# A change to a kernel

A Trainium2 kernel in raw Bass. Each change is traced through the code before it is run; then its result is given, and at the end why.

## The inputs

The reference program's inputs, by name, type and shape:

~~~text
x: float32 [16, 64, 512]
ctx_4096: float32 [16, 64, 512]
itok_BxS2_0_2047: int32 [16, 64]
L0_xattn_Wq: float32 [512, 512]
L0_xattn_Wk: float32 [512, 128]
L0_xattn_Wv: float32 [512, 128]
L0_xattn_Wo: float32 [512, 512]
L0_ffn_A_w: float32 [512, 512]
L0_ffn_B_w: float32 [512, 512]
L0_ffn_Wq_w: float32 [16, 512]
L0_ffn_keys: float32 [64, 16]
~~~

## The kernel

This version passes the check below. Parts that the changes do not touch are left out, as marked.

~~~python
import numpy as np
import concourse.bass as bass
from concourse import mybir
from contextlib import ExitStack
F32 = mybir.dt.float32
F32R = mybir.dt.float32r
I32 = mybir.dt.int32
ALU = mybir.AluOpType
ACT = mybir.ActivationFunctionType
AX = mybir.AxisListType
P = 128
BATCH = 64
D = 512
DK = D // P
HD = 16
KVH = 8
REP = 4
RAW = 3
XN = 6
PAIRS = KVH // 2
# ... lines 21 to 23 left out
KV = KVH * HD
# ... lines 25 to 28 left out
AM = E + D
HALF = AM // 2
Z0 = HALF - E
TOKENS = 1024
T = TOKENS // P
J = HD // 2
EPS = 1e-5
# ... lines 36 to 42 stand in the diff
PI_A = float(np.round(TWO_PI * 2 ** 8) / 2 ** 8)
PI_B = float(np.round((TWO_PI - PI_A) * 2 ** 20) / 2 ** 20)
PI_C = float(np.float32(TWO_PI - PI_A - PI_B))
PI_LOW = float(np.nextafter(np.float32(np.pi), np.float32(0)))
def build(nc, x, cT, pos, wq, wkv, wo, aT, router, bT, out):
    ctx = ExitStack()
    with ctx:
# ... lines 50 to 55 left out
        x_sb = sb("x_sb", [P, XN, D])
        cT_in = sb("cT_in", [P, 2, DK, P])
        wq_sb = sb("wq_sb", [P, DK, D])
        wkv_sb = sb("wkv_sb", [P, DK, 2 * KV])
        pos_sb = sb("pos_sb", [P, T], I32)
        wq_hi, wq_lo = sb("wq_hi", [P, DK, D], F32R), sb("wq_lo", [P, DK, D], F32R)
        wkv_hi, wkv_lo = sb("wkv_hi", [P, DK, 2 * KV], F32R), sb("wkv_lo", [P, DK, 2 * KV], F32R)
        wo_hi, wo_lo = sb("wo_hi", [P, REP, D], F32R), sb("wo_lo", [P, REP, D], F32R)
        am_hi, am_lo = sb("am_hi", [P, DK, AM], F32R), sb("am_lo", [P, DK, AM], F32R)
        b_hi, b_lo = sb("b_hi", [P, DK, D], F32R), sb("b_lo", [P, DK, D], F32R)
        am_sb = sb("am_sb", [P, DK, AM])
        late = sb("late", [P, REP, D])
        wo_sb, x2, z_sb, zg = late[:], late[:, 0:2, :], late[:, 2, :], late[:, 3, :]
        b_sb = sb("b_sb", [P, DK, D])
# ... lines 70 to 88 left out
        xh = sb("xh", [P, D])
        xT_raw = sb("xT_raw", [P, DK, P])
        xT_hi, xT_lo = sb("xT_hi", [P, DK, P], F32R), sb("xT_lo", [P, DK, P], F32R)
        cT_hi, cT_lo = sb("cT_hi", [P, DK, P], F32R), sb("cT_lo", [P, DK, P], F32R)
        q_a, q_b, q_r = sb("q_a", [P, D]), sb("q_b", [P, D]), sb("q_r", [P, D])
        k_a, k_b, k_r = sb("k_a", [P, KV]), sb("k_b", [P, KV]), sb("k_r", [P, KV])
# ... lines 95 to 101 left out
        neg_top = sb("neg_top", [P, 2, 2, KVH])
        m_split = sb("m_split", [P, 2, PAIRS, 2, 2 * KVH], F32R)
# ... lines 104 to 108 left out
        oT_hi = sb("oT_hi", [P, REP, 2, BATCH], F32R)
        oT_lo = sb("oT_lo", [P, REP, 2, BATCH], F32R)
        x2_sum, x2_mean = sb("x2_sum", [P, 1]), sb("x2_mean", [P, 1])
        x2_c = sb("x2_c", [P, D])
        bn2, mv2, ve2, rstd2 = sb("bn2", [P, 6]), sb("mv2", [P, 2]), sb("ve2", [P, 1]), sb("rstd2", [P, 1])
        x2T_hi, x2T_lo = sb("x2T_hi", [P, DK, P], F32R), sb("x2T_lo", [P, DK, P], F32R)
# ... lines 115 to 119 left out
        res = sb("res", [P, D])
        ps_s = pb("ps_s", [P, 4, D])
        ps_w0, ps_w1 = pb("ps_w0", [P, D]), pb("ps_w1", [P, D])
        ps_t0, ps_t1 = pb("ps_t0", [P, D]), pb("ps_t1", [P, D])
# ... lines 124 to 142 stand in the diff
        ld_x = [sem(f"ld_x{t}") for t in range(T)]
        ld_c = [sem(f"ld_c{t}") for t in range(T)]
        ld_wq = [sem(f"ld_wq{k}") for k in range(DK)]
# ... lines 146 to 150 left out
        wq_h, wq_l, wkv_h, wkv_l = sem("wq_h"), sem("wq_l"), sem("wkv_h"), sem("wkv_l")
        wo_h, wo_l, am_h, am_l, b_h, b_l = (sem(n) for n in ("wo_h", "wo_l", "am_h", "am_l", "b_h", "b_l"))
        route_ps, route_ok = sem("route_ps"), sem("route_ok")
        stat1, rstd1_ok, shift1_ok = sem("stat1"), sem("rstd1_ok"), sem("shift1_ok")
        xh_ok, xhT_ps = sem("xh_ok"), sem("xhT_ps")
        x_raw_ok, x_hi_ok, x_lo_ok = sem("x_raw_ok"), sem("x_hi_ok"), sem("x_lo_ok")
        c_hi_ok, c_lo_ok = sem("c_hi_ok"), sem("c_lo_ok")
        kv_ps, q_ps = sem("kv_ps"), sem("q_ps")
        k_rot, v_st_ok = sem("k_rot"), sem("v_st_ok")
        q_rot, q_r_ok = sem("q_rot"), sem("q_r_ok")
        kT_ps, kT_hi_ok, kT_lo_ok = sem("kT_ps"), sem("kT_hi_ok"), sem("kT_lo_ok")
        qT_ps, qT_hi_ok, qT_lo_ok = sem("qT_ps"), sem("qT_hi_ok"), sem("qT_lo_ok")
        k_bd_ok, v_bd_ok = sem("k_bd_ok"), sem("v_bd_ok")
        s_ps, max_ok, m_hi_ok, m_lo_ok = sem("s_ps"), sem("max_ok"), sem("m_hi_ok"), sem("m_lo_ok")
        m_ps, mT_ok, sT_ps, exp_ok = sem("m_ps"), sem("mT_ok"), sem("sT_ps"), sem("exp_ok")
        o_ps, o_step, o_ok = sem("o_ps"), sem("o_step"), sem("o_ok")
        oT_hi_ok, oT_lo_ok = sem("oT_hi_ok"), sem("oT_lo_ok")
        y_ps, x2_ok, mean2_ok, x2_c_ok = sem("y_ps"), sem("x2_ok"), sem("mean2_ok"), sem("x2_c_ok")
        stat2, rstd2_ok = sem("stat2"), sem("rstd2_ok")
        x2T_ps, x2T_hi_ok, x2T_lo_ok = sem("x2T_ps"), sem("x2T_hi_ok"), sem("x2T_lo_ok")
        z_ps, s_ok, z_ok = sem("z_ps"), sem("s_ok"), sem("z_ok")
        top_step, e_ok, zg_ok = sem("top_step"), sem("e_ok"), sem("zg_ok")
        zT_ps, zT_hi_ok, zT_lo_ok = sem("zT_ps"), sem("zT_hi_ok"), sem("zT_lo_ok")
        up_ps, res_ok, stored = sem("up_ps"), sem("res_ok"), sem("stored")
        block = ctx.enter_context(nc.Block())
        @block.sync
        def _(sp):
# ... lines 178 to 214 left out
            for half in range(2):
                cols = slice(D // 2 * half, D // 2 * (half + 1))
# ... lines 217 to 220 left out
        def _(pool):
            def split_lo(lo, raw, hi, high, low, k):
                pool.wait_ge(high, k + 1)
                pool.tensor_tensor(lo[:, k, :], raw[:, k, :], hi[:, k, :].bitcast(F32),
                                   ALU.subtract).then_inc(low, 1)
# ... lines 226 to 234 left out
            def c_low(t):
                pool.wait_ge(c_hi_ok, t - RAW + 1)
# ... lines 237 to 240 left out
            def rotated_q(t):
                pool.wait_ge(q_rot, 2 * t + 2)
                pool.wait_ge(qT_ps, t)
                pool.tensor_tensor(q_r[:].rearrange("p (r k d) -> p k r d", r=REP, k=KVH),
                                   q_a[:].rearrange("p (k r d) -> p k r d", r=REP, k=KVH),
                                   q_b[:].rearrange("p (k r d) -> p k r d", r=REP, k=KVH),
                                   ALU.add).then_inc(q_r_ok, 1)
            def k_blocks(t, n):
                bd, kT, ok = ((k_bd_hi, kT_hi, kT_hi_ok), (k_bd_lo, kT_lo, kT_lo_ok))[n]
# ... lines 250 to 252 left out
                pool.tensor_tensor(
                    bd[:, t % 2],
                    kT[:].bitcast(F32).rearrange("p (b q) -> p b q", b=2).unsqueeze(2)
# ... lines 256 to 261 stand in the diff
                                   oT_hi[:].bitcast(F32), ALU.subtract).then_inc(oT_lo_ok, 1)
            def deviation2(t):
                pool.wait_ge(stat2, 3 * t + 3)
                if t >= 1:
                    pool.wait_ge(top_step, STEPS * t)
                    pool.wait_ge(e_ok, t)
                pool.tensor_tensor(rstd2[:], ve2[:], neg_half[:], ALU.pow).then_inc(rstd2_ok, 1)
            def gated(t):
                pool.wait_ge(top_step, STEPS * t + STEPS)
                pool.wait_ge(z_ok, 2 * t + 2)
                if t >= 1:
                    pool.wait_ge(zT_ps, t)
                pool.tensor_tensor(zg.rearrange("p (e r) -> p e r", r=RANK),
                                   z_sb.rearrange("p (e r) -> p e r", r=RANK),
                                   gate[:].unsqueeze(2).broadcast_to([P, E, RANK]),
                                   ALU.mult).then_inc(zg_ok, 1)
# ... lines 278 to 287 left out
            pool.affine_select(out=head_mask[:], in_=head_mask[:], compare_op=ALU.is_ge, fill=0.0, base=0,
                               pattern=[[-HD, KVH]], channel_multiplier=1).then_inc(mask_step, 1)
            pool.memset(v_bd[:], 1.0).then_inc(v_ones, 1)
            pool.wait_ge(mask_step, 3)
            pool.affine_select(out=head_mask[:], in_=head_mask[:], compare_op=ALU.is_ge, fill=0.0, base=HD - 1,
                               pattern=[[HD, KVH]], channel_multiplier=-1).then_inc(mask_step, 1)
# ... lines 294 to 301 left out
            def first():
# ... lines 303 to 314 left out
                for k in range(REP - 1):
                    split_lo(wo_lo, wo_sb, wo_hi, wo_h, wo_l, k)
                rotated_q(1)
            def second():
                k_blocks(1, 0)
                k_blocks(1, 1)
                split_lo(wo_lo, wo_sb, wo_hi, wo_h, wo_l, 3)
                deviation1(3)
                split_lo(am_lo, am_sb, am_hi, am_h, am_l, 0)
# ... lines 324 to 354 stand in the diff
                deviation2(m)
                o_low(l)
                gated(m)
                deviation2(l)
# ... lines 359 to 364 left out
        def _(act):
            act.dma_start(pos_sb[:], pos).then_inc(ld_pos, 16)
            act.dma_start(cT_in[:, 0], cT[0]).then_inc(ld_c[0], 16)
            def split_hi(hi, raw, high, k):
                act.activation(hi[:, k, :], raw[:, k, :], ACT.Copy).then_inc(high, 1)
            def c_high(t):
                act.wait_ge(ld_c[t], 16)
                if t > RAW:
                    act.wait_ge(kv_ps, t)
                    act.wait_ge(c_lo_ok, t - RAW)
                act.activation(cT_hi[:], cT_in[:, t % 2], ACT.Copy).then_inc(c_hi_ok, 1)
            def normalise(t):
                act.wait_ge(shift1_ok, t)
                act.wait_ge(xhT_ps, t)
                act.activation(xh[:], x_sb[:, t % XN, :], ACT.Identity, scale=rstd1[:], bias=shift1[:]).then_inc(xh_ok, 1)
            def x_high(t):
                act.wait_ge(xhT_ps, t + 1)
# ... lines 382 to 385 left out
            def values_out(t):
                act.wait_ge(kv_ps, t + 1)
                if t < RAW:
                    act.wait_ge(k_rot, 3 * t + 2)
                if t >= 1:
                    act.wait_ge(v_bd_ok, 4 * t)
                act.activation(v_st[:], ps_w1[:, KV:2 * KV], ACT.Copy).then_inc(v_st_ok, 1)
            def value_blocks(t):
# ... lines 394 to 398 left out
                for b in range(2):
                    for h in range(2):
                        act.activation(
# ... lines 402 to 404 left out
                            ACT.Copy).then_inc(v_bd_ok, 1)
            def k_high(t):
                act.wait_ge(kT_ps, t + 1)
                if t >= 1:
                    act.wait_ge(k_bd_ok, 2 * t)
                act.activation(kT_hi[:], kT_bank(t), ACT.Copy).then_inc(kT_hi_ok, 1)
            def q_high(t):
                act.wait_ge(qT_ps, t + 1)
                if t >= 2:
                    act.wait_ge(sT_ps, t - 1)
# ... lines 415 to 420 stand in the diff
                    act.wait_ge(sT_ps, t)
                act.activation(mT[:], mT_bank(t).rearrange("p (r q) -> p r q", r=2), ACT.Copy)\
                   .then_inc(mT_ok, 1)
            def exps(t, c):
                act.wait_ge(sT_ps, t + 1)
                if t >= 1:
                    act.wait_ge(o_ps, t)
                act.activation(eT[:, c].rearrange("p b n -> p (b n)"), ps_s[:, c, :], ACT.Exp)\
                   .then_inc(exp_ok, 1)
            def o_high(t):
                act.wait_ge(o_ok, t + 1)
                if t >= 1:
                    act.wait_ge(y_ps, t)
                    act.wait_ge(oT_lo_ok, t)
                act.activation(oT_hi[:], o_n[:].rearrange("p (b r q) -> p r b q", b=2, r=REP), ACT.Copy)\
                   .then_inc(oT_hi_ok, 1)
            def x2_centre(t):
                act.wait_ge(mean2_ok, t + 1)
                if t >= 1:
                    act.wait_ge(x2T_ps, t)
                act.activation(x2_c[:], x2_of(t), ACT.Identity, bias=x2_mean[:]).then_inc(x2_c_ok, 1)
# ... lines 442 to 449 stand in the diff
                if t >= 1:
                    act.wait_ge(top_step, STEPS * t)
                    act.wait_ge(zg_ok, t)
                act.activation(s_sb[:], z_bank(t, 0)[:, 0:E], ACT.Copy).then_inc(s_ok, 1)
            def z_first(t):
                act.activation(z_sb[:, 0:Z0], z_bank(t, 0)[:, E:HALF], ACT.Copy).then_inc(z_ok, 1)
            def z_second(t):
                act.wait_ge(z_ps, 2 * t + 2)
                act.activation(z_sb[:, Z0:D], z_bank(t, 1), ACT.Copy).then_inc(z_ok, 1)
            def expert_exps(t):
                act.wait_ge(s_ok, t + 1)
                act.wait_ge(rstd2_ok, t + 1)
                act.wait_ge(top_step, STEPS * t + 3)
                act.activation(e_sb[:], s_sb[:], ACT.Exp, scale=rstd2[:], bias=neg_max[:]).then_inc(e_ok, 1)
            def z_high(t):
                act.wait_ge(zT_ps, t + 1)
                if t >= 1:
                    act.wait_ge(up_ps, t)
                act.activation(zT_hi[:], ps_t1[:].rearrange("p (k q) -> p k q", k=DK), ACT.Copy)\
                   .then_inc(zT_hi_ok, 1)
            def x_raw(t):
                act.wait_ge(xhT_ps, t + 1)
                if t >= 1:
                    act.wait_ge(q_ps, t)
                act.activation(xT_raw[:], xhT_bank(t)[:].rearrange("p (k q) -> p k q", k=DK), ACT.Copy)\
                   .then_inc(x_raw_ok, 1)
            def first():
# ... lines 477 to 491 stand in the diff
                values_out(0)
                act.activation(preload[:, 1:2], half_pi[:], ACT.Exp)
                k_high(0)
                normalise(1)
                for k in range(2, DK):
                    act.wait_ge(ld_wq[k], 16)
                    split_hi(wq_hi, wq_sb, wq_h, k)
                x_raw(1)
                q_high(0)
# ... lines 501 to 515 left out
            def second():
# ... lines 517 to 529 left out
                o_high(0)
                act.wait_ge(ld_b, 16)
                for k in range(DK):
                    split_hi(b_hi, b_sb, b_h, k)
                m_out(1)
# ... lines 535 to 554 stand in the diff
                value_blocks(p)
                m_out(n)
                x2_centre(i)
# ... lines 558 to 584 stand in the diff
                expert_exps(l)
                z_high(l)
            first()
# ... lines 588 to 592 left out
        def _(dve):
            def split_lo(lo, raw, hi, high, low, k):
                dve.wait_ge(high, k + 1)
                dve.tensor_tensor(lo[:, k, :], raw[:, k, :], hi[:, k, :].bitcast(F32), ALU.subtract)\
                   .then_inc(low, 1)
            def statistics1(t):
                dve.wait_ge(ld_x[t], 16)
                dve.bn_stats(bn1[:], x_sb[:, t % XN, :]).then_inc(stat1, 1)
# ... lines 601 to 608 left out
            def x_low(t):
                dve.wait_ge(x_hi_ok, t - RAW + 1)
                dve.tensor_tensor(xT_lo[:], xhT_bank(t)[:].rearrange("p (k q) -> p k q", k=DK),
                                  xT_hi[:].bitcast(F32), ALU.subtract).then_inc(x_lo_ok, 1)
            def table(at, t, n):
                return cs[:, t, at:at + HD].rearrange("p (s j) -> p s j", s=2).unsqueeze(1)\
                    .broadcast_to([P, n, 2, J])
            def rotate_k(t):
# ... lines 617 to 627 stand in the diff
                dve.tensor_tensor(k_r[:], k_a[:], k_b[:], ALU.add).then_inc(k_rot, 1)
            def k_low(t):
                dve.wait_ge(kT_hi_ok, t + 1)
                if t >= 1:
                    dve.wait_ge(k_bd_ok, 2 * t)
                dve.tensor_tensor(kT_lo[:], kT_bank(t), kT_hi[:].bitcast(F32), ALU.subtract)\
                   .then_inc(kT_lo_ok, 1)
            def rotate_q(t):
                H = REP * KVH
# ... lines 637 to 640 left out
                dve.tensor_tensor(q_a[:].rearrange("p (h s j) -> p h s j", h=H, s=2), w,
                                  table(0, t, H), ALU.mult).then_inc(q_rot, 1)
                dve.tensor_tensor(q_b[:].rearrange("p (h s j) -> p h s j", h=H, s=2), w[:, :, ::-1, :],
                                  table(HD, t, H), ALU.mult).then_inc(q_rot, 1)
            def q_low(t):
                dve.wait_ge(qT_hi_ok, t + 1)
                dve.tensor_tensor(qT_lo[:, t % 2].rearrange("p b r q -> p r b q"),
                                  ps_t0[:].rearrange("p (r b q) -> p r b q", r=REP, b=2),
                                  qT_hi[:, t % 2].bitcast(F32).rearrange("p b r q -> p r b q"),
                                  ALU.subtract).then_inc(qT_lo_ok, 1)
            def top(t, b):
                dve.wait_ge(s_ps, 2 * t + b + 1)
                if t >= 1 and b == 0:
                    dve.wait_ge(m_lo_ok, t)
                for half in range(2):
                    dve.tensor_reduce(neg_top[:, :, b, HALF_H * half:HALF_H * (half + 1)],
# ... lines 657 to 670 stand in the diff
                dve.wait_ge(o_ps, t + 1)
                dve.transpose(o_s[:].rearrange("p h u g d -> p (h u g d)"),
                              ps_o.rearrange("p h n -> p (h n)")).then_inc(o_step, 1)
                meanwhile()
                dve.wait_ge(o_step, n + 1)
                for h in range(2):
                    mm = dve.reciprocal(inv[:, h, :], o_s[:, h, :, 1 - h, 0])
                mm.then_inc(o_step, 1)
                dve.wait_ge(o_step, n + 2)
                for h in range(2):
                    mm = dve.tensor_tensor(o_t[:, :, h, :], o_s[:, h, :, h, :],
                                           inv[:, h, :].unsqueeze(2).broadcast_to([P, HD, HD]), ALU.mult)
                mm.then_inc(o_step, 1)
                dve.wait_ge(o_step, n + 3)
                if t >= 1:
                    dve.wait_ge(oT_lo_ok, t)
# ... lines 687 to 700 stand in the diff
                    dve.wait_ge(x2_c_ok, t)
                dve.tensor_scalar_mul(x2_mean[:], x2_sum[:], -1.0 / D).then_inc(mean2_ok, 1)
            def statistics2(t):
                dve.wait_ge(x2_ok, t + 1)
                dve.bn_stats(bn2[:], x2_of(t)).then_inc(stat2, 1)
                dve.wait_ge(stat2, 3 * t + 1)
                dve.bn_aggr(mv2[:], bn2[:]).then_inc(stat2, 1)
                dve.wait_ge(stat2, 3 * t + 2)
                if t >= 1:
# ... lines 710 to 718 stand in the diff
                dve.memset(e_top[:, 0:1], 0.0).then_inc(top_step, 1)
                dve.max(top_a[:], s_sb[:]).then_inc(top_step, 1)
                dve.wait_ge(rstd2_ok, t + 1)
                dve.wait_ge(top_step, n + 2)
                dve.tensor_scalar(neg_max[:], top_a[:, 0:1], rstd2[:], -1.0, ALU.mult, ALU.mult)\
# ... lines 724 to 745 left out
            def gated_last():
                t = T - 1
                dve.wait_ge(top_step, STEPS * t + STEPS)
                dve.wait_ge(zT_ps, t)
                for half, part in enumerate((slice(0, Z0), slice(Z0, D))):
                    dve.wait_ge(z_ps, 2 * t + 1 + half)
                    dve.tensor_tensor(zg[:, part].rearrange("p (e r) -> p e r", r=RANK),
                                      z_bank(t, half)[:, E * (1 - half):HALF].rearrange("p (e r) -> p e r", r=RANK),
                                      gate[:, part.start // RANK:part.stop // RANK].unsqueeze(2)
                                      .broadcast_to([P, (part.stop - part.start) // RANK, RANK]),
                                      ALU.mult).then_inc(zg_ok, 1)
            def result_last():
                t = T - 1
                dve.wait_ge(x2T_ps, T)
                for half in range(2):
                    cols = slice(D // 2 * half, D // 2 * (half + 1))
# ... lines 762 to 768 left out
            def z_low(t):
                dve.wait_ge(zT_hi_ok, t + 1)
                dve.tensor_tensor(zT_lo[:], ps_t1[:].rearrange("p (k q) -> p k q", k=DK),
                                  zT_hi[:].bitcast(F32), ALU.subtract).then_inc(zT_lo_ok, 1)
            def result(t):
                dve.wait_ge(up_ps, t + 1)
                if t >= 1:
                    dve.wait_ge(stored, 16 * t)
                dve.tensor_tensor(res[:], ps_w0[:], x2_of(t), ALU.add).then_inc(res_ok, 1)
            def first():
# ... lines 779 to 815 left out
                dve.tensor_copy(sel[:].rearrange("p b (h k) -> p b h k", h=2),
                                pick_sum[:].unsqueeze(3).broadcast_to([P, 2, 2, BATCH])).then_inc(sel_ok, 1)
# ... lines 818 to 822 left out
                dve.wait_ge(q_rot, 2)
                dve.tensor_tensor(q_r[:].rearrange("p (r k d) -> p k r d", r=REP, k=KVH),
                                  q_a[:].rearrange("p (k r d) -> p k r d", r=REP, k=KVH),
                                  q_b[:].rearrange("p (k r d) -> p k r d", r=REP, k=KVH),
                                  ALU.add).then_inc(q_r_ok, 1)
# ... lines 828 to 836 left out
            def second():
                rotate_k(2)
                q_low(1)
                attend(0)
                k_low(2)
                top(1, 0)
                top(1, 1)
                m_parts(1)
                rotate_q(2)
                residual(0)
                x_low(3)
# ... lines 848 to 896 stand in the diff
            first()
            second()
            for i in range(1, T - 2):
# ... lines 900 to 902 left out
        def _(pe):
            def product(dst, hi, lo, w_hi, w_lo, cols, chunks=range(DK)):
# ... lines 905 to 909 left out
            def high_part(dst, hi, w_hi, w_lo, cols):
                for k in range(DK):
                    pe.matmul(dst, hi(k), w_hi[:, k, cols], start=(k == 0), stop=False)
                    pe.matmul(dst, hi(k), w_lo[:, k, cols], start=False, stop=False)
            def low_part(dst, lo, w_hi, cols):
                for k in range(DK):
                    mm = pe.matmul(dst, lo(k), w_hi[:, k, cols], start=False, stop=(k == DK - 1))
                return mm
            def chunk(t):
                return lambda k: t[:, k, :]
            def turn(dst, src, n):
                for k in range(n):
                    mm = pe.transpose(dst[:, P * k:P * (k + 1)], src[:, P * k:P * (k + 1)], ident[:])
                return mm
# ... lines 924 to 939 left out
            def project_q(t, chunks):
                if t == RAW:
                    pe.wait_ge(wq_l, DK)
                pe.wait_ge(x_hi_ok, t - RAW + 1)
                pe.wait_ge(x_lo_ok, t - RAW + 1)
                return product(ps_w0[:], chunk(xT_hi), chunk(xT_lo), wq_hi, wq_lo, slice(0, D), chunks)
# ... lines 946 to 966 left out
            def turn_m(t):
                pe.wait_ge(m_lo_ok, t + 1)
                for rp in range(2):
                    mm = pe.transpose(mT_bank(t)[:, P * rp:P * (rp + 1)],
                                      m_split[:, rp].bitcast(F32).rearrange("p c j n -> p (c j n)"), ident[:])
                mm.then_inc(m_ps, 1)
            def turned_scores(t):
                pe.wait_ge(mT_ok, t + 1)
# ... lines 975 to 987 left out
            def values(t):
                pe.wait_ge(exp_ok, 4 * t + 4)
                pe.wait_ge(v_bd_ok, 4 * t + 4)
                for b in range(2):
                    for c in range(PAIRS):
                        for h in range(2):
                            rows = slice(ROWS * h, ROWS * (h + 1))
                            mm = pe.matmul(ps_o[QUAD * c:QUAD * (c + 1), h, 2 * P * b:2 * P * (b + 1)],
                                           v_bd[rows, t % 2, b, c, :], eT[rows, c, b, :], start=True, stop=True)
                mm.then_inc(o_ps, 1)
            def out_high(t):
# ... lines 999 to 1023 stand in the diff
            def up_high(t):
                if t == 0:
                    pe.wait_ge(b_l, DK)
                pe.wait_ge(zT_hi_ok, t + 1)
                high_part(ps_w0[:], chunk(zT_hi), b_hi, b_lo, slice(0, D))
            def up_low(t):
                pe.wait_ge(zT_lo_ok, t + 1)
                low_part(ps_w0[:], chunk(zT_lo), b_hi, slice(0, D)).then_inc(up_ps, 1)
# ... lines 1032 to 1039 left out
            def raw_q(t, k):
                pe.wait_ge(x_raw_ok, t + 1)
                if t >= 1:
                    pe.wait_ge(q_rot, 2 * t)
                return pe.matmul(ps_w0[:], xT_raw[:, k, :], wq_sb[:, k, :], start=(k == 0), stop=(k == DK - 1))
            def first():
# ... lines 1046 to 1074 left out
                pe.wait_ge(kT_lo_ok, 2)
                turn_m(0)
                pe.wait_ge(qT_lo_ok, 1)
                turn_xh(2)
            def second():
# ... lines 1080 to 1093 left out
                project_out(0)
                pe.wait_ge(qT_lo_ok, 2)
                turn_xh(3)
# ... lines 1097 to 1187 stand in the diff
                pe.wait_ge(zT_hi_ok, T)
                for half in range(2):
                    cols = slice(D // 2 * half, D // 2 * (half + 1))
                    high_part(up_bank(half), chunk(zT_hi), b_hi, b_lo, cols)
                    pe.wait_ge(zT_lo_ok, T)
                    low_part(up_bank(half), chunk(zT_lo), b_hi, cols).then_inc(up_ps, 1)
# ... lines 1194 to 1227 left out
~~~

## The check

Each version is built for the chip and then run in the instruction-level simulator with its race detector on. The run must end, and the outputs must be finite and agree with the reference within bounds. A version can fail by a data race, a semaphore race, a deadlock, NaN or inf, wrong values, a read of memory that it has not written, or a refusal by the build. The simulator fills memory that was never written with NaN and refuses most reads of bytes that still belong to an earlier tile.

## Change 1, to the kernel above

~~~diff
--- before.py
+++ after.py
@@ -36,7 +36,7 @@
 SCALE = float(HD) ** -0.5
 GATE_SCALE = 32 / TOP
 STEPS = 12
-WARM = 18
+WARM = 12
 TAKEN = -3.0e38
 MAGIC = 1.5 * 2.0 ** 23
 TWO_PI = 2 * np.pi
@@ -124,19 +124,28 @@
         ps_o = ps_s[:, 0:2, :]
         ROUTE = ps_s[:, 0, 0:DK * E]
         def z_bank(t, half):
-            if t == T - 2:
-                return ps_s[:, 2 + half, 0:HALF]
-            if half == 0 or t < T - 3:
+            if t == T - 1:
+                return ps_s[:, half, 0:HALF]
+            if half == 0 or t < T - 4:
                 return ps_w1[:, 0:HALF]
-            return ps_w0[:, 0:HALF] if t < T - 1 else ps_s[:, 2, 0:HALF]
+            return ps_w0[:, 0:HALF] if t == T - 4 else ps_s[:, 3, 0:HALF]
+        def m_raw():
+            return neg_top[:].rearrange("p r b h -> p r (b h)").unsqueeze(2)\
+                .broadcast_to([P, 2, PAIRS, 2 * KVH])
         def x2_of(t):
-            return x2[:, t % 2, :] if t < T - 1 else xh[:]
+            return (x2[:, 0, :], x2[:, 1, :], wq_sb[:, 0, :])[t % 3]
+        def x2T_of(t):
+            return (x2T_hi, x2T_lo) if t < T - 1 else (xT_hi, xT_lo)
+        def x2T_bank(t):
+            return ps_t0 if t == T - 1 else ps_t1
+        def y_bank(t):
+            return ps_w1[:] if t < T - 1 else ps_s[:, 2, :]
         def xhT_bank(t):
             return ps_t1 if t == 1 or t > RAW else ps_t0
         def kT_bank(t):
             return (ps_t1 if t < RAW else ps_t0)[:, 0:P]
         def mT_bank(t):
-            return (ps_t1 if t < 2 or t == T - 1 else ps_t0)[:, 0:2 * P]
+            return (ps_t1 if t < 2 else ps_t0)[:, 0:2 * P]
         def up_bank(half):
             return (ps_w0, ps_t0)[half][:, 0:D // 2]
         ld_pos, ld_router, ld_wo, ld_am, ld_b = (sem("ld_" + n) for n in ("pos", "router", "wo", "am", "b"))
@@ -256,6 +265,14 @@
                     .broadcast_to([P, 2, HALF_H, BATCH]),
                     half_mask[:].unsqueeze(1).unsqueeze(3).broadcast_to([P, 2, HALF_H, BATCH]),
                     ALU.mult).then_inc(k_bd_ok, 1)
+            def added_k(t):
+                pool.wait_ge(k_rot, 3 * t + 2)
+                pool.wait_ge(kT_ps, t)
+                pool.tensor_tensor(k_r[:], k_a[:], k_b[:], ALU.add).then_inc(k_rot, 1)
+            def m_low(t):
+                pool.wait_ge(m_hi_ok, t + 1)
+                pool.tensor_tensor(m_split[:, :, :, 1, :], m_raw(), m_split[:, :, :, 0, :].bitcast(F32),
+                                   ALU.subtract).then_inc(m_lo_ok, 1)
             def o_low(t):
                 pool.wait_ge(oT_hi_ok, t + 1)
                 pool.tensor_tensor(oT_lo[:], o_n[:].rearrange("p (b r q) -> p r b q", b=2, r=REP),
@@ -324,31 +341,35 @@
                 split_lo(am_lo, am_sb, am_hi, am_h, am_l, 1)
                 o_low(0)
                 split_lo(am_lo, am_sb, am_hi, am_h, am_l, 2)
-                split_lo(am_lo, am_sb, am_hi, am_h, am_l, 3)
-                split_lo(b_lo, b_sb, b_hi, b_h, b_l, 0)
                 rotated_q(2)
                 c_low(3)
-                split_lo(b_lo, b_sb, b_hi, b_h, b_l, 1)
             def step(i):
-                f, n, p = i - 1, i + 1, i + 2
+                f, n, p = i - 2, i + 1, i + 2
                 if p + 1 < T:
                     deviation1(p + 1)
-                deviation2(f)
-                if i == 1:
+                if f >= 0:
+                    gated(f)
+                else:
                     k_blocks(n, 0)
                     k_blocks(n, 1)
-                gated(f)
-                if i == 1:
-                    split_lo(b_lo, b_sb, b_hi, b_h, b_l, 2)
-                    split_lo(b_lo, b_sb, b_hi, b_h, b_l, 3)
+                    split_lo(am_lo, am_sb, am_hi, am_h, am_l, 3)
+                    for k in range(2):
+                        split_lo(b_lo, b_sb, b_hi, b_h, b_l, k)
+                deviation2(i - 1)
+                added_k(p)
                 o_low(i)
+                m_low(n)
                 k_blocks(p, 0)
                 k_blocks(p, 1)
+                rotated_q(p)
                 if p + 1 < T:
                     c_low(p + 1)
-                rotated_q(p)
+                if f < 0:
+                    for k in range(2, DK):
+                        split_lo(b_lo, b_sb, b_hi, b_h, b_l, k)
             def last():
-                l, m, a = T - 1, T - 2, T - 3
+                l, m, a, z = T - 1, T - 2, T - 3, T - 4
+                gated(z)
                 deviation2(a)
                 o_low(m)
                 gated(a)
@@ -415,6 +436,10 @@
                 act.activation(qT_hi[:, t % 2].rearrange("p b r q -> p r b q"),
                                ps_t0[:].rearrange("p (r b q) -> p r b q", r=REP, b=2),
                                ACT.Copy).then_inc(qT_hi_ok, 1)
+            def m_high(t):
+                act.wait_ge(max_ok, 4 * t + 4)
+                act.wait_ge(m_ps, t)
+                act.activation(m_split[:, :, :, 0, :], m_raw(), ACT.Copy).then_inc(m_hi_ok, 1)
             def m_out(t):
                 act.wait_ge(m_ps, t + 1)
                 if t >= 1:
@@ -442,8 +467,8 @@
             def x2_high(t):
                 act.wait_ge(x2T_ps, t + 1)
                 if t >= 1:
-                    act.wait_ge(z_ps, 2 * t)
-                act.activation(x2T_hi[:], ps_t0[:].rearrange("p (k q) -> p k q", k=DK), ACT.Copy)\
+                    act.wait_ge(z_ps, 2 * t if t < T - 1 else 2 * T - 4)
+                act.activation(x2T_of(t)[0][:], x2T_bank(t)[:].rearrange("p (k q) -> p k q", k=DK), ACT.Copy)\
                    .then_inc(x2T_hi_ok, 1)
             def expert_scores(t):
                 act.wait_ge(z_ps, 2 * t + 1)
@@ -477,15 +502,17 @@
                 act.wait_ge(const_ok, J + 1)
                 act.activation(preload[:, 0:1], half_pi[:], ACT.Sin)
                 act.wait_ge(ld_wkv, 16)
-                for k in range(DK):
-                    split_hi(wkv_hi, wkv_sb, wkv_h, k)
+                split_hi(wkv_hi, wkv_sb, wkv_h, 0)
+                split_hi(wkv_hi, wkv_sb, wkv_h, 1)
+                x_raw(0)
+                split_hi(wkv_hi, wkv_sb, wkv_h, 2)
+                split_hi(wkv_hi, wkv_sb, wkv_h, 3)
                 act.wait_ge(rope_step, 9)
                 act.activation(cs[:, :, 24:32], rem[:, 2], ACT.Sin).then_inc(cs_ok, 1)
                 act.activation(cs[:, :, 16:24], rem[:, 2], ACT.Sin, scale=-1.0).then_inc(cs_ok, 1)
                 for c in range(2):
                     act.activation(cs[:, :, 8 * c:8 * c + 8], abs_r[:], ACT.Sin, scale=-1.0,
                                    bias=half_pi[:]).then_inc(cs_ok, 1)
-                x_raw(0)
                 for k in range(2):
                     act.wait_ge(ld_wq[k], 16)
                     split_hi(wq_hi, wq_sb, wq_h, k)
@@ -535,20 +562,24 @@
                 x_high(3)
                 x2_centre(0)
             def step(i):
-                f, n, p = i - 1, i + 1, i + 2
-                x2_high(f)
+                f, g, n, p = i - 2, i - 1, i + 1, i + 2
                 for c in range(PAIRS - 1):
                     exps(i, c)
-                expert_scores(f)
+                if f >= 0:
+                    expert_scores(f)
                 exps(i, PAIRS - 1)
-                z_first(f)
-                expert_exps(f)
+                if f >= 0:
+                    z_first(f)
+                    expert_exps(f)
+                    z_second(f)
+                x2_high(g)
                 q_high(n)
-                z_second(f)
                 values_out(p)
                 o_high(i)
                 k_high(p)
-                z_high(f)
+                if f >= 0:
+                    z_high(f)
+                m_high(n)
                 if p + 1 < T:
                     normalise(p + 1)
                     c_high(p + 1)
@@ -558,27 +589,33 @@
                 if p + 1 < T:
                     x_high(p + 1)
             def last():
-                l, m, a = T - 1, T - 2, T - 3
+                l, m, a, z = T - 1, T - 2, T - 3, T - 4
+                for c in range(PAIRS - 1):
+                    exps(m, c)
+                expert_scores(z)
+                exps(m, PAIRS - 1)
+                z_first(z)
+                q_high(l)
+                expert_exps(z)
+                z_second(z)
                 x2_high(a)
+                z_high(z)
+                m_out(l)
+                o_high(m)
                 for c in range(PAIRS):
-                    exps(m, c)
+                    exps(l, c)
                 expert_scores(a)
                 z_first(a)
-                q_high(l)
-                o_high(m)
+                expert_exps(a)
                 z_second(a)
-                m_out(l)
-                expert_exps(a)
-                for c in range(PAIRS):
-                    exps(l, c)
+                o_high(l)
                 x2_centre(m)
+                x2_high(m)
                 z_high(a)
-                x2_high(m)
-                o_high(l)
                 expert_scores(m)
                 z_first(m)
+                expert_exps(m)
                 x2_high(l)
-                expert_exps(m)
                 z_second(m)
                 expert_scores(l)
                 z_high(m)
@@ -617,11 +654,14 @@
                 dve.wait_ge(kv_ps, t + 1)
                 if t >= RAW:
                     dve.wait_ge(v_st_ok, t + 1)
+                    dve.wait_ge(k_rot, 3 * t)
                 k_ps = ps_w1[:, 0:KV].rearrange("p (h s j) -> p h s j", h=KVH, s=2)
                 dve.tensor_tensor(k_a[:].rearrange("p (h s j) -> p h s j", h=KVH, s=2), k_ps,
                                   table(0, t, KVH), ALU.mult).then_inc(k_rot, 1)
                 dve.tensor_tensor(k_b[:].rearrange("p (h s j) -> p h s j", h=KVH, s=2), k_ps[:, :, ::-1, :],
                                   table(HD, t, KVH), ALU.mult).then_inc(k_rot, 1)
+                if t >= RAW:
+                    return
                 dve.wait_ge(k_rot, 3 * t + 2)
                 if t >= 1:
                     dve.wait_ge(kT_ps, t)
@@ -657,14 +697,12 @@
                                       ps_s[:, 2 * (1 - b) + half, :].rearrange("p (r h k) -> p r h k", r=2, h=HALF_H),
                                       AX.X, ALU.max, negate=True).then_inc(max_ok, 1)
             def m_parts(t):
-                raw = neg_top[:].rearrange("p r b h -> p r (b h)").unsqueeze(2)\
-                    .broadcast_to([P, 2, PAIRS, 2 * KVH])
                 dve.wait_ge(max_ok, 4 * t + 4)
                 if t >= 1:
                     dve.wait_ge(m_ps, t)
-                dve.tensor_copy(m_split[:, :, :, 0, :], raw).then_inc(m_hi_ok, 1)
+                dve.tensor_copy(m_split[:, :, :, 0, :], m_raw()).then_inc(m_hi_ok, 1)
                 dve.wait_ge(m_hi_ok, t + 1)
-                dve.tensor_tensor(m_split[:, :, :, 1, :], raw, m_split[:, :, :, 0, :].bitcast(F32), ALU.subtract)\
+                dve.tensor_tensor(m_split[:, :, :, 1, :], m_raw(), m_split[:, :, :, 0, :].bitcast(F32), ALU.subtract)\
                    .then_inc(m_lo_ok, 1)
             def attend(t, meanwhile=lambda: None):
                 n = 3 * t
@@ -687,14 +725,11 @@
                 dve.transpose(o_n[:], o_t[:].rearrange("p u g d -> p (u g d)")).then_inc(o_ok, 1)
             def residual(t):
                 dve.wait_ge(y_ps, t + 1)
-                if t == T - 1:
-                    dve.wait_ge(xhT_ps, T)
-                elif t >= 2:
-                    dve.wait_ge(res_ok, t - 1)
-                    dve.wait_ge(x2_c_ok, t - 1)
+                if t >= 3:
+                    dve.wait_ge(res_ok, t - 2)
                 if t >= 1:
                     dve.wait_ge(mean2_ok, t)
-                dve.scalar_tensor_tensor(x2_of(t), ps_w1[:], 1.0, x_sb[:, t % XN, :], ALU.mult, ALU.add,
+                dve.scalar_tensor_tensor(x2_of(t), y_bank(t), 1.0, x_sb[:, t % XN, :], ALU.mult, ALU.add,
                                          accum_out=x2_sum[:]).then_inc(x2_ok, 1)
                 dve.wait_ge(x2_ok, t + 1)
                 if t >= 1:
@@ -710,9 +745,10 @@
                     dve.wait_ge(rstd2_ok, t)
                 dve.tensor_scalar_add(ve2[:], mv2[:, 1:2], EPS).then_inc(stat2, 1)
             def x2_low(t):
+                hi, lo = x2T_of(t)
                 dve.wait_ge(x2T_hi_ok, t + 1)
-                dve.tensor_tensor(x2T_lo[:], ps_t0[:].rearrange("p (k q) -> p k q", k=DK),
-                                  x2T_hi[:].bitcast(F32), ALU.subtract).then_inc(x2T_lo_ok, 1)
+                dve.tensor_tensor(lo[:], x2T_bank(t)[:].rearrange("p (k q) -> p k q", k=DK),
+                                  hi[:].bitcast(F32), ALU.subtract).then_inc(x2T_lo_ok, 1)
             def route(t, meanwhile=lambda: None):
                 n = STEPS * t
                 dve.wait_ge(s_ok, t + 1)
@@ -848,49 +884,51 @@
                 statistics2(0)
                 statistics1(4)
             def step(i):
-                f, n, p = i - 1, i + 1, i + 2
-                x2_low(f)
+                f, g, n, p = i - 2, i - 1, i + 1, i + 2
                 if p > RAW:
                     x_low(p)
                 if p + 2 < T:
                     statistics1(p + 2)
-                route(f)
-                if i == 1:
-                    q_low(n)
-                    attend(i)
-                else:
-                    attend(i, lambda: q_low(n))
+                if f >= 0:
+                    route(f)
+                x2_low(g)
+                attend(i, lambda: q_low(n))
                 rotate_k(p)
                 top(n, 0)
                 top(n, 1)
                 k_low(p)
                 rotate_q(p)
-                m_parts(n)
-                z_low(f)
+                if f >= 0:
+                    z_low(f)
                 residual(i)
                 statistics2(i)
-                result(f)
+                if f >= 0:
+                    result(f)
             def last():
-                l, m, a = T - 1, T - 2, T - 3
-                x2_low(a)
+                l, m, a, z = T - 1, T - 2, T - 3, T - 4
+                route(z)
                 q_low(l)
-                attend(m)
-                top(l, 0)
+                attend(m, lambda: top(l, 0))
                 top(l, 1)
                 m_parts(l)
-                route(a, lambda: residual(m))
+                x2_low(a)
+                z_low(z)
+                route(a)
+                attend(l)
+                residual(m)
                 statistics2(m)
-                attend(l)
-                z_low(a)
+                result(z)
                 x2_low(m)
                 residual(l)
                 x2_centre_last()
                 statistics2(l)
-                route(m, lambda: x2_low(l))
+                route(m)
+                z_low(a)
+                x2_low(l)
                 result(a)
                 route(l)
+                gated_last()
                 z_low(m)
-                gated_last()
                 result(m)
                 z_low(l)
                 result_last()
@@ -999,25 +1037,29 @@
                 if t == 0:
                     pe.wait_ge(wo_l, REP)
                 pe.wait_ge(oT_hi_ok, t + 1)
-                high_part(ps_w1[:], lambda k: oT_hi[:, k].rearrange("p b q -> p (b q)"), wo_hi, wo_lo, slice(0, D))
+                high_part(y_bank(t), lambda k: oT_hi[:, k].rearrange("p b q -> p (b q)"), wo_hi, wo_lo, slice(0, D))
             def out_low(t):
                 pe.wait_ge(oT_lo_ok, t + 1)
-                low_part(ps_w1[:], lambda k: oT_lo[:, k].rearrange("p b q -> p (b q)"), wo_hi, slice(0, D))\
+                low_part(y_bank(t), lambda k: oT_lo[:, k].rearrange("p b q -> p (b q)"), wo_hi, slice(0, D))\
                     .then_inc(y_ps, 1)
             def project_out(t):
                 out_high(t)
                 out_low(t)
             def turn_x2(t):
                 pe.wait_ge(x2_c_ok, t + 1)
-                turn(ps_t0, x2_c, DK).then_inc(x2T_ps, 1)
-            def project_down(t, half):
+                turn(x2T_bank(t), x2_c, DK).then_inc(x2T_ps, 1)
+            def down_high(t, half):
                 if t == 0:
                     pe.wait_ge(am_l, DK)
-                cols = slice(HALF * half, HALF * (half + 1))
                 pe.wait_ge(x2T_hi_ok, t + 1)
-                high_part(z_bank(t, half), chunk(x2T_hi), am_hi, am_lo, cols)
+                high_part(z_bank(t, half), chunk(x2T_of(t)[0]), am_hi, am_lo, slice(HALF * half, HALF * (half + 1)))
+            def down_low(t, half):
                 pe.wait_ge(x2T_lo_ok, t + 1)
-                low_part(z_bank(t, half), chunk(x2T_lo), am_hi, cols).then_inc(z_ps, 1)
+                low_part(z_bank(t, half), chunk(x2T_of(t)[1]), am_hi, slice(HALF * half, HALF * (half + 1)))\
+                    .then_inc(z_ps, 1)
+            def project_down(t, half):
+                down_high(t, half)
+                down_low(t, half)
             def turn_zg(t):
                 pe.wait_ge(zg_ok, t + 1 if t < T - 1 else T + 1)
                 turn(ps_t1, zg, DK).then_inc(zT_ps, 1)
@@ -1097,91 +1139,104 @@
                 pe.wait_ge(kT_lo_ok, 3)
                 turn_m(1)
             def step(i):
-                f, n, p = i - 1, i + 1, i + 2
-                if i == 1:
-                    turned_scores(i)
-                    pe.wait_ge(q_rot, 6)
+                f, g, n, p = i - 2, i - 1, i + 1, i + 2
+                turned_scores(i)
+                if f >= 0:
+                    pe.wait_ge(x2_ok, i)
+                    project_down(f, 0)
+                    if f >= 1:
+                        pe.wait_ge(res_ok, f)
+                    else:
+                        pe.wait_ge(q_rot, 2 * p)
                     project_q(p, [0])
-                    pe.wait_ge(x_lo_ok, 1)
-                    turn_x2(f)
+                    pe.wait_ge(z_ok, 2 * f + 1)
+                    project_down(f, 1)
+                    turn_x2(g)
                 else:
-                    pe.wait_ge(mT_ok, i + 1)
-                    turn_x2(f)
-                    turned_scores(i)
-                pe.wait_ge(x2_ok, i)
-                project_down(f, 0)
-                if i >= 2:
-                    pe.wait_ge(res_ok, f)
-                    project_q(p, [0])
-                project_q(p, [1])
+                    pe.wait_ge(q_rot, 2 * p)
+                    project_q(p, [0, 1, 2])
+                    turn_x2(g)
                 values(i)
-                pe.wait_ge(x2T_lo_ok, i)
                 turn_q(n)
-                pe.wait_ge(z_ok, 2 * f + 1)
-                project_down(f, 1)
-                project_q(p, [2])
-                pe.wait_ge(z_ok, 2 * i)
+                if f >= 0:
+                    project_q(p, [1])
+                    pe.wait_ge(z_ok, 2 * f + 2)
+                else:
+                    pe.wait_ge(x2_ok, i)
                 project_kv(p)
                 scores(n, 0)
                 scores(n, 1)
-                pe.wait_ge(kT_lo_ok, n + 1)
-                turn_zg(f)
+                pe.wait_ge(x2T_lo_ok, i)
+                if f >= 0:
+                    project_q(p, [2])
+                    turn_zg(f)
                 project_q(p, [3]).then_inc(q_ps, 1)
-                pe.wait_ge(qT_lo_ok, n + 1)
                 turn_k(p)
                 pe.wait_ge(v_st_ok, p + 1)
+                pe.wait_ge(k_rot, 3 * p + 2)
                 project_out(i)
-                pe.wait_ge(q_rot, 2 * p + 2)
-                up_high(f)
+                if f >= 0:
+                    pe.wait_ge(q_rot, 2 * p + 2)
+                    up_high(f)
                 pe.wait_ge(kT_lo_ok, p + 1)
                 turn_m(n)
-                up_low(f)
+                if f >= 0:
+                    up_low(f)
                 if p + 1 < T:
                     turn_xh(p + 1)
             def last():
-                l, m, a = T - 1, T - 2, T - 3
-                pe.wait_ge(mT_ok, m + 1)
-                turn_x2(a)
+                l, m, a, z = T - 1, T - 2, T - 3, T - 4
                 turned_scores(m)
                 pe.wait_ge(x2_ok, m)
-                project_down(a, 0)
-                pe.wait_ge(x2T_lo_ok, m)
+                project_down(z, 0)
+                pe.wait_ge(mT_ok, m + 1)
                 turn_q(l)
+                pe.wait_ge(res_ok, z)
+                project_down(z, 1)
                 values(m)
+                turn_x2(a)
                 scores(l, 0)
-                pe.wait_ge(res_ok, a)
-                project_down(a, 1)
                 scores(l, 1)
+                pe.wait_ge(z_ok, 2 * z + 1)
+                down_high(a, 0)
+                pe.wait_ge(x2T_lo_ok, a + 1)
+                turn_zg(z)
+                pe.wait_ge(qT_lo_ok, T)
+                turn_m(l)
+                pe.wait_ge(z_ok, 2 * z + 2)
+                down_low(a, 0)
+                turned_scores(l)
+                up_high(z)
+                up_low(z)
+                values(l)
                 pe.wait_ge(z_ok, 2 * a + 1)
                 out_high(m)
-                pe.wait_ge(kT_lo_ok, T)
-                turn_m(l)
                 out_low(m)
-                turned_scores(l)
-                values(l)
+                project_down(a, 1)
+                project_out(l)
+                pe.wait_ge(x2T_lo_ok, a + 1)
+                pe.wait_ge(zT_lo_ok, z + 1)
+                turn_x2(m)
+                pe.wait_ge(x2T_lo_ok, m + 1)
+                turn_zg(a)
+                pe.wait_ge(x2_ok, l)
+                project_down(m, 0)
                 pe.wait_ge(mT_ok, T)
-                turn_zg(a)
-                pe.wait_ge(qT_lo_ok, T)
-                turn_x2(m)
+                turn_x2(l)
                 pe.wait_ge(z_ok, 2 * a + 2)
+                project_down(m, 1)
+                pe.wait_ge(res_ok, z + 1)
                 up_high(a)
-                pe.wait_ge(x2_ok, l)
-                project_out(l)
                 up_low(a)
-                project_down(m, 0)
-                pe.wait_ge(x2T_lo_ok, l)
-                turn_x2(l)
-                project_down(m, 1)
-                pe.wait_ge(x2_ok, T)
+                pe.wait_ge(o_step, 3 * T - 2)
                 project_down(l, 0)
-                pe.wait_ge(z_ok, 2 * m + 1)
                 project_down(l, 1)
-                pe.wait_ge(zT_lo_ok, l - 1)
+                pe.wait_ge(zT_lo_ok, a + 1)
                 turn_zg(m)
-                pe.wait_ge(res_ok, m)
+                pe.wait_ge(res_ok, a + 1)
                 up_high(m)
                 up_low(m)
-                pe.wait_ge(zT_lo_ok, l)
+                pe.wait_ge(zT_lo_ok, m + 1)
                 turn_zg(l)
                 pe.wait_ge(res_ok, l)
                 pe.wait_ge(x2T_lo_ok, T)
~~~

### Trace

1. Inventory, in diff order.
 - `WARM` goes 18 to 12.
 - `z_bank`, `x2_of`, `x2T_of`, `x2T_bank`, `y_bank` and `mT_bank` reassign PSUM banks and `x2` slots. `wq_sb[:, 0, :]` becomes a third `x2` slot.
 - GpSimd gains `added_k` (`k_rot`) and `m_low` (`m_lo_ok`). Its step now gates `f = i - 2`.
 - ScalarE gains `m_high`, `x_raw(0)` moves up, and step and last are reordered.
 - VectorE: `rotate_k` returns early for t >= 3, `residual` loses two waits, and step and last are reordered.
 - TensorE: `project_down` is split in two, and step and last are reordered with new waits.

2. Range. T = 8, so step runs i = 1..5 and f = -1..3. In last, l, m, a, z = 7, 6, 5, 4. Every f from 0 to 7 is covered once on each engine. `deviation2` covers 0..4 in step and 5, 6, 7 in last.

3. `x2` slots. Could `residual(t)` overwrite a live x2(t-3)? `result(t-3)` is ordered by `res_ok, t - 2`. The read in `x2_centre(t-3)` precedes `turn_x2`, which precedes `project_out(t)` on TensorE, so `y_ps` covers it. For t = 2 the slot is `wq_sb[:, 0, :]`. Its readers are `raw_q(0..2)` and the wq splits. `project_q(3)` waits `wq_l, DK` in step 1, ahead of `project_out(2)`. `residual(7)` needs `res_ok` 5, and `result(z)` stands before it in VectorE's last.

4. `k_rot` across two engines. For t = 3, `rotate_k` waits 9 and makes 10 and 11; `added_k` waits 11 and makes 12. For t = 4 it waits 12, so `k_a` and `k_b` have been read. TensorE's `k_rot, 3 * p + 2` before `project_out(i)` protects `ps_w1`. `k_r` is guarded by `kT_ps, t`. The increments form a chain, so no wait is met by the wrong one.

5. `m_split` across engines. `m_parts(1)` brings `m_lo_ok` to 2; `turn_m(1)` then makes `m_ps` 2. `m_high(2)` waits `max_ok` 12 and `m_ps` 2, and `m_low(2)` waits `m_hi_ok` 3. At the end `m_parts(7)` waits `m_ps` 7. `neg_top` is rewritten only after `m_lo_ok, t`. The operands are SBUF with three free dims, as in other GpSimd and ScalarE instructions here; no GpSimd operand is in PSUM.

6. The wait `qT_lo_ok, n + 1` before `turn_k(p)` is gone, and both use `ps_t0`. Is q_low(n) finished? `turn_k(p)` needs `k_r`, made by `added_k(p)` after `rotate_k(p)`. On VectorE `rotate_k(p)` follows `attend(i, lambda: q_low(n))`. The Trainium skill describes VectorE's queue as strict FIFO, so later VectorE completions follow q_low. The wait inside `turn_k` is not printed; it must cover `k_r`.

7. `ps_t1` in a step with i = 2. xhT(4) is read by `x_low(4)`, and `project_q(4,[0])` waits `x_lo_ok` before `turn_x2(1)`. `turn_zg(0)` follows `x2T_lo_ok, 2`. `turn_xh(5)` follows `up_low(0)`, which waits `zT_lo_ok`. At i = 1, mT(1) was read before `turned_scores(1)`, which waits `mT_ok`, and `turn_xh(4)` follows `x2T_lo_ok, 1`.

8. `ps_w1` and `ps_w0` at i = 2. `x2_ok` 2, then down(0,0); `z_ok` 1, then down(0,1); `z_ok` 2, then kv(4); `v_st_ok` 5 and `k_rot` 14, then y(2). On `ps_w0`, q(4) starts after `q_rot` 8 and `up_high(0)` follows `q_rot` 10. At i = 3 `res_ok` 1 guards q(5).

9. Cycle check at i = 2. `expert_exps(0)` needs `route(0)` up to `top_step` 3, and that part needs only `s_ok`, and `rstd2_ok` from step 1. ScalarE then meets `z_second(0)`: its `z_ps` 2 needs `z_ok` 1 and `x_lo_ok` 2, and VectorE runs `x_low(4)` first. GpSimd's `gated(0)`, `deviation2(1)` and `added_k(4)` need `route(0)`, `z_ok` 2 and `rotate_k(4)`. `o_low(2)`, `m_low(3)` and `k_blocks(4)` follow `o_high`, `m_high` and `k_low`. No cycle.

10. The tail, first half. `turned_scores(6)`; down(4,0) into `ps_w1` after `x2_ok` 6; `turn_q(7)`; down(4,1) into `ps_w0` after `res_ok` 4; `values(6)`; `turn_x2(5)`; scores(7). VectorE runs route(4), `q_low(7)`, and `attend(6)` with `top(7,0)` inside, which needs only `scores(7,0)`. ScalarE's `expert_exps(4)` needs route(4), first in VectorE's last. `turn_m(7)` on `ps_t0` follows `qT_lo_ok` 8. `up_high(4)` on `ps_w0` follows `z_ok` 10.

11. Split group in `ps_w1`: `down_high(5,0)` opens after `z_ok` 9 and `down_low(5,0)` closes it. Between them `turn_zg` writes `ps_t1` and `turn_m` writes `ps_t0`, so no start flag hits that bank. y(6) follows `z_ok` 11.

12. Tail, `ps_s`. `values(7)` waits `exp_ok` 32, so banks 2 and 3 are free. down(5,1) takes bank 3 and y(7) bank 2. down(6,1) reuses bank 3 after `z_ok` 12. down(7) takes banks 0 and 1 after `o_step` 22, which is 3·7 + 1, the transpose of `ps_o`. `residual(7)` reads bank 2, which nobody rewrites.

13. Tail deadlock test. y(7) needs `o_low(7)` on GpSimd, behind `deviation2(6)`, which needs `statistics2(6)`. VectorE reaches that after `attend(7)` and `residual(6)`, and y(6) is issued before y(7). `x2_low(6)` needs `x2_high(6)`, hence `turn_x2(6)` after y(7), already enabled. `up_low(5)` needs `z_low(5)` after route(6), whose scores come from down(6,0), issued earlier. `x2_low(7)` follows, then down(7). `gated_last` needs `z_ps` 16 and `zT_ps` 7, both ahead of `up_low(6)`, so moving `z_low(m)` behind it blocks nothing.

14. `x2_high(7)` writes `xT_hi`, last read by q(7), long before `x2T_ps` 8. Its bank `ps_t0` is free after `mT_ok` 8, and final up half 1 in `ps_t0` follows `x2T_lo_ok, T`. `turn_x2(6)` and `turn_zg(5)` in `ps_t1` are separated by `zT_lo_ok` 5 and `x2T_lo_ok` 7. `zg_ok` reaches 7 + 2 = 9 = T + 1.

15. `x_raw(0)` now precedes two wkv splits. TensorE's first lines are left out, so whether `turn_xh(0)` comes before a matmul needing all of wkv cannot be read. `x2_centre_last` and the waits in `scores` are also unprinted; no printed line contradicts them.

16. Weighing. No printed line yields a fault. The riskiest access is `turn_k(p)` onto `ps_t0` without the old wait, closed by `rotate_k` following `q_low` on VectorE and `added_k` waiting `k_rot, 3 * t + 2`. The residual danger is a startup deadlock or a tail ordering in unprinted lines. The forecast is a pass.

Verdict before the run: it passes the check (chance of passing: 77 in 100).

### Result

The version passed the check.

## Why change 1 passed

A near version failed with a data race:

~~~text
PsumBankConflict: PSUM bank conflict (core 0): Activation READ(ps_t1) and the earlier PE WRITE(ps_t1) both use PSUM bank 7, partitions 0-31, and nothing orders them: the earlier instruction is PE instruction #1068 and engine Activation is only synchronized with PE instructions through #1066.
Prior Instruction I-3017 :  PE Matmult out=[dt.float32@ps_t1_set+128:[[512, 128], [1, 128]]] in=[dt.float32@ident_set:[[128, 128], [1, 128]], dt.float32@m_split_set+128:[[256, 128], [1, 128]]] start_tensor_calc=True stop_tensor_calc=True is_transpose=True tile_size=(128, 128) tile_position=(0, 0)  update:S[m_ps]++1
[cut]
~~~

From that version to this one:

~~~diff
--- before.py
+++ after.py
@@ -146,5 +146,5 @@
             return (ps_t1 if t < RAW else ps_t0)[:, 0:P]
         def mT_bank(t):
-            return (ps_t1 if t < 2 or t == T - 1 else ps_t0)[:, 0:2 * P]
+            return (ps_t1 if t < 2 else ps_t0)[:, 0:2 * P]
         def up_bank(half):
             return (ps_w0, ps_t0)[half][:, 0:D // 2]
~~~

The easiest place to break is the tail of TensorE: `turn_zg(z)`, a wait on `qT_lo_ok, T`, then `turn_m(l)`. `turn_zg` always fills `ps_t1`, and ScalarE (`z_high(z)`) and VectorE (`z_low(z)`) read it afterwards. Nothing between the two turns waits for those reads. `return (ps_t1 if t < 2 else ps_t0)[:, 0:2 * P]` puts mT(7) in `ps_t0`, where the printed `qT_lo_ok, T` wait is the right one: the previous occupant, qT(7), has been read.

The near version differs only there and sends mT(7) to `ps_t1`. Its message names the second transpose of `m_split` (`+128`, incrementing `m_ps`), PE #1068, against an Activation read of `ps_t1` ordered only through #1066. The read is likely `z_high(4)`: it waits `zT_ps` 5, and the later `m_out(l)` would have waited for `m_ps` 8. Two transposes of `turn_m` fit the gap from 1066 to 1068.

In the earlier kernel the same bank choice was safe because `turn_zg(4)` stood in step 5, where `up_low(4)` behind it waited `zT_lo_ok` 5 ahead of `turn_m(l)`; `turn_zg(a)` came after `turn_m(l)`, with `mT_ok, T` between them.

The rule comes from the message, and the Trainium skill agrees: two engines on one PSUM bank and quadrant must be ordered.

On a chip. No chip run of this version is shown, and a pass in the simulator leaves that open.

The trace in hindsight. The forecast was right. Steps 10 and 11 decided it: "`turn_m(7)` on `ps_t0` follows `qT_lo_ok` 8" and "`turn_zg` writes `ps_t1` and `turn_m` writes `ps_t0`". They do not test what `ps_t1` would have cost, and step 16 ranks `turn_k(p)` as riskiest instead. The trace also omits the pair `turn_x2(5)`, `turn_zg(4)` in `ps_t1`, which `pe.wait_ge(x2T_lo_ok, a + 1)` closes with value 6.

Recounted, no step reaches a false conclusion, but two are loosely worded. In step 14 only `x2T_lo_ok` 7 stands between `turn_x2(6)` and `turn_zg(5)`; `zT_lo_ok` 5 stands before `turn_x2(6)` and separates it from `turn_zg(4)`. In step 2 "on each engine" is too wide for the gating: GpSimd's `gated` covers 0 to 6, and VectorE's `gated_last` takes 7. Step 6 leaned on the unprinted wait inside `turn_k`; step 15 listed the start-up lines, `x2_centre_last` and `scores` as unprinted. The pass settles those doubts for the simulator.

To carry over. When a tail is reordered so that two transposes become neighbours on TensorE, check each helper that picks a PSUM bank by index: the waits ahead of the second one, between the two or earlier, must cover the readers of the bank that it writes.
